# A change to a kernel

A Trainium2 kernel in raw Bass. Each change is traced through the code before it is run; then its result is given, and at the end why.

## The inputs

From the reference program:

~~~python
kernel_name = 'mk_recurrent_d1_jaxref_r4_3ddf59'
~~~

The reference program's inputs, by name, type and shape:

~~~text
L0_attn_hidden_states: float32 [4, 1024, 256]
L0_attn_attn_norm_w: float32 [256]
L0_attn_Wq: float32 [256, 1024]
L0_attn_Wk: float32 [256, 1024]
L0_attn_Wv: float32 [256, 1024]
L0_attn_Wo: float32 [1024, 256]
L0_attn_attn_out_norm_w: float32 [128]
L0_attn_mlp_norm_w: float32 [256]
L0_attn_Wgate: float32 [256, 1024]
L0_attn_Wup: float32 [256, 1024]
L0_attn_Wdown: float32 [1024, 256]
L0_ffn_w_gate: float32 [704, 256]
L0_ffn_w_up: float32 [704, 256]
L0_ffn_w_down: float32 [256, 704]
~~~

## The kernel

This version passes the check below. Parts that the changes do not touch are left out, as marked.

~~~python
from contextlib import ExitStack
import concourse.bass as bass
from concourse import mybir
ALU = mybir.AluOpType
ACT = mybir.ActivationFunctionType
AX_X = mybir.AxisListType.X
F32 = mybir.dt.float32
F32R = mybir.dt.float32r
U32 = mybir.dt.uint32
I32 = mybir.dt.int32
P = 128
BANK = 512
QUAD = 32
QUADS = P // QUAD
# ... lines 15 to 19 left out
HI, LO = 0, 1
# ... lines 21 to 29 left out
        self.tensor, self.at, self.width = tensor, 0, width
# ... lines 31 to 42 left out
def build(nc, x, attn_w, Wq, Wk, Wv, Wo, out_w, mlp_w, Wgate, Wup, Wdown, w_gate, w_up, w_down, out):
    batches, tokens, D = x.shape
    HD = Wq.shape[1]
    H = HD // P
    KD = D // P
# ... lines 48 to 54 left out
    CH = BANK // P
    TB = CH * P
    HALVES = tokens // TB
    BLOCKS = batches * HALVES
    STEPS = HALVES * H
# ... lines 60 to 62 left out
    WCOLS = KD * HD
# ... lines 64 to 66 left out
    x_blocks = x.rearrange("b (s c p) d -> (b s) p c d", p=P, c=CH)
# ... lines 68 to 70 left out
    kept_xq, kept_h2 = (nc.dram_tensor(name, (BLOCKS, QUADS, P, KD * CH * QUAD), F32).ap()
# ... lines 72 to 77 left out
    with ctx:
        def sb(name, shape, dt):
            return ctx.enter_context(nc.sbuf_tensor(name, shape, dt))
        def sem(name):
            return ctx.enter_context(nc.semaphore(name))
# ... lines 83 to 90 left out
        wq, wk, wv = (r[:, :].rearrange(proj, a=2, k=KD) for r in (r_q, r_k, r_v))
        wo = r_o[:, :].rearrange("p (a h n) -> p a h n", a=2, h=H)
# ... lines 93 to 109 left out
        nw_out = sb("nw_out", [P, 1], F32)
        eps = sb("eps", [P, 1], F32)
        warm = sb("warm", [P, 1], F32)
        WORK = 17500
        work = sb("work", [P, WORK], F32)
        one = Arena(work, WORK)
        x_in = one.cut(CH, D)
# ... lines 117 to 122 left out
        kT = one.cut(TB)
        not_yet = one.at
        k_tok = one.cut(CH, P)
        attn = one.cut(CH, P)
        oT = one.cut(CH, P)
        squares = one.cut(CH, P)
        squares16 = squares.rearrange("p c n -> p (c n)").bitcast(mybir.dt.bfloat16)\
            .rearrange("p (c d) -> p c d", c=CH)
        x2 = one.cut(CH, ROW)
        x2_end = one.at
        state = one.cut(CH - 1, P)
        carry = one.cut(H, P)
        assert one.at - not_yet >= 2 * WCOLS
# ... lines 136 to 147 stand in the diff
        w4_tile = one.cut(max(PIECE4))
        w4_scale = one.cut(3, max(PIECE4) // FP4_GROUP)
# ... lines 150 to 155 stand in the diff
        def by_quads(tile, k):
            return tile.rearrange("p (c k a t) -> p k c a t", c=CH, k=KD, a=QUADS)[:, k]
# ... lines 158 to 172 left out
        two.at = v_at
        raw_gate4 = two.cut(KD, N4)
        two.at = v_at + CH * BANK
# ... lines 176 to 179 left out
        xq_in = two.cut(CH * D)
# ... lines 181 to 184 left out
        two.at = qT_at
# ... lines 186 to 191 left out
        two.at = x2_end
# ... lines 193 to 195 left out
        two.at = 0
# ... lines 197 to 204 left out
        def split_product(pe, out_ap, weight, activation, kinds, first, last, skip=False):
            for n, (wp, ap) in enumerate(PRODUCTS):
# ... lines 207 to 209 left out
                done = pe.matmul(out_ap, a, b, start=first and n == 0, stop=last and n == 2,
                                 skip_group_check=skip)
            return done
        B_Q, B_K, B_V, B_SCORE, B_STATE, B_O, B_Y = 0, 1, 2, 3, 4, 5, 6
        B_TURN = B_V
# ... lines 215 to 229 stand in the diff
        x_rounded, xq_ready, xq_stored = sem("x_rounded"), sem("xq_turned"), sem("xq_stored")
        h2_ready, h2_turned, h2_stored = sem("h2_ready"), sem("h2_turned"), sem("h2_stored")
        x_loaded, xn_ready = sem("x_loaded"), sem("xn_ready")
        first_x = [sem(f"first_x_chunk{c}_loaded") for c in range(CH)]
# ... lines 234 to 239 left out
        k_done, k_ready = sem("k_done"), sem("k_ready")
        v_done, v_ready = sem("v_done"), sem("v_ready")
# ... lines 242 to 250 left out
        y_done, x2_summed, x2_sq_ready = sem("y_done"), sem("x2_summed"), sem("x2_sq_ready")
        x2_root_ready, x2_ready, x2_stored = sem("x2_root_ready"), sem("x2_ready"), sem("x2_stored")
        attn_cleared = sem("attn_cleared")
# ... lines 254 to 266 left out
        PIECES = len(PIECE_OF)
# ... lines 268 to 271 left out
        xq_loaded, h2_loaded, xb_loaded = sem("xq_loaded"), sem("h2_loaded"), sem("xb_loaded")
# ... lines 273 to 303 left out
        with nc.Block() as block:
            @block.sync
# ... lines 306 to 316 stand in the diff
                        sp.wait_ge(k_perm_ready, 1)
                    else:
# ... lines 319 to 332 left out
                def attention_transfers(b, j, first, final):
                    t0, n0 = b * STEPS, b * HALVES
# ... lines 335 to 339 left out
                    if h == 0:
                        sp.wait_ge(gu_ready, n + 1)
                        if n:
                            sp.wait_ge(xq_stored, 16 * n)
# ... lines 344 to 354 left out
                    if h == (CH if n == BLOCKS - 1 else H - 1):
                        if n + 2 < BLOCKS:
                            sp.wait_ge(x_rounded, n + 1)
# ... lines 358 to 371 stand in the diff
                          .then_inc(h2_stored, 16)
# ... lines 373 to 378 stand in the diff
                        sp.wait_ge(xq_ready, BLOCKS)
                        sp.dma_start(raw_down4[0], kept_w4[4]).then_inc(down4_loaded, 16)
                        sp.wait_ge(h2_turned, BLOCKS)
                        sp.dma_start(raw_down4[1], kept_w4[5]).then_inc(down4_loaded, 16)
                def load_piece(m, quads):
                    i, k = PIECE_OF[m]
                    for a in quads:
                        rows = w4_tile[a * QUAD:(a + 1) * QUAD, 0:PIECE4[m]]
                        if i < 2:
                            w = (w_gate, w_up)[i].rearrange("(b p) d -> p b d", p=QUAD)
                            at = k * P + a * QUAD
# ... lines 390 to 394 left out
                        for f in range(T4 // 2):
                            at = (k * T4 // 2 + f) * P + a * QUAD
                            if at >= N4:
                                at -= REST4
                            sp.dma_start(rows[:, f], w[:, :, at:at + QUAD]).then_inc(piece_loaded, 16)
                def load_turned(to, quads, done_sem):
                    for q in range(QUADS):
# ... lines 402 to 407 stand in the diff
                    for j in range(ROLL, STEPS):
                        attention_transfers(b, j, False, False)
                    for j in range(ROLL):
                        attention_transfers(b + 1, j, False, False)
                for j in range(ROLL, STEPS):
                    attention_transfers(batches - 1, j, False, True)
                sp.wait_ge(o_done, batches * STEPS)
                sp.wait_ge(h2_stored, 16 * 2)
                load_turned(h2_in, kept_h2[0], h2_loaded)
# ... lines 417 to 434 left out
                for n in range(BLOCKS):
                    exchange4(n * CH)
                    if n == 0:
                        sp.wait_ge(wdown_ready, 2)
                        sp.dma_start(xb, x_blocks[0]).then_inc(xb_loaded, 16)
# ... lines 440 to 444 left out
                    if n == 0:
                        sp.dma_start(x2b, kept[0][:, :, 0:D]).then_inc(xb_loaded, 16)
                    else:
                        sp.wait_ge(res_ready, n)
                        sp.dma_start(out_blocks[n - 1], res).then_inc(out_stored, 16)
                        sp.dma_start(xb, x_blocks[n]).then_inc(xb_loaded, 16)
                        if n == BLOCKS - 1:
                            sp.wait_ge(x2_stored, 16 * (BLOCKS + 1))
                        sp.dma_start(x2b, kept[n][:, :, 0:D]).then_inc(xb_loaded, 16)
# ... lines 454 to 466 left out
                for i, (c0, c1) in enumerate(((0, CH - 1), (CH - 1, CH))):
                    sp.wait_ge(res_ready, BLOCKS + i)
                    sp.dma_start(out_blocks[BLOCKS - 1][:, c0:c1, :], res[:, c0:c1, :]).then_inc(out_stored, 16)
# ... lines 470 to 473 left out
            def _(pool):
# ... lines 475 to 481 left out
                pool.affine_select(out=causal[:, :, :], in_=causal[:, :, :], compare_op=ALU.is_ge, fill=0.0,
# ... lines 483 to 489 stand in the diff
                    pool.wait_ge(sum_read, n + 2)
                    for c in range(CH):
                        pool.wait_ge(g4_ready, n * CH + c + 2)
                        pool.tensor_tensor(res[:, c, :], res[:, c, :], g4[:, c, :], ALU.mult).then_inc(product_ready, 1)
# ... lines 494 to 499 left out
            def _(pe):
# ... lines 501 to 544 left out
                pe.wait_ge(w_ready, 1)
                for k in range(KD):
                    pe.wait_ge(hT_hi, k + 1)
                    for wp in (HI, LO):
                        pe.matmul(ps[:, B_K, :], wk[:, wp, k, 0:P], hT[:, 0, HI, k, :], start=k == 0 and wp == HI,
                                  stop=False)
                for k in range(KD):
                    pe.wait_ge(hT_ready, k + 1)
                    done = pe.matmul(ps[:, B_K, :], wk[:, HI, k, 0:P], hT[:, 0, LO, k, :], start=False,
                                     stop=k == KD - 1)
                done.then_inc(k_done, 1)
                pe.wait_ge(w_ready, 2)
                project(wq, B_Q, 0, 0, q_done)
# ... lines 558 to 564 stand in the diff
                        m = n * 2 * CH + 2 * c + e
                        gate_bank, up_bank = banks4(n, c, e)
                        both = ((wgate4, gate_bank, gate4_done), (wup4, up_bank, up4_done))
                        for w, bank, done_sem in [both[i] for i in networks]:
                            if w is wgate4:
                                if (c, e) == (0, 0):
                                    pe.wait_ge(xT_ready, n * TURNS + KD)
                                if m > 1:
                                    pe.wait_ge(s_gate4_ready, m)
                            elif n == 0 and c == 0:
                                if e:
                                    pe.wait_ge(o_norm_ready, batches * STEPS)
                            elif n == 0 and c == 1:
                                pe.wait_ge(h4_ready, 2)
                                pe.wait_ge(x2_summed, BLOCKS + 1)
                            else:
                                pe.wait_ge(h4_ready, m - 1)
                            for k in range(KD):
                                done = split_product(pe, ps[:, bank, 0:HALF4],
                                                     lambda a: w[:, a, k, e * HALF4:(e + 1) * HALF4],
                                                     lambda a: xqT[:, a, k, c * P:(c + 1) * P],
                                                     "activation stationary", k == 0, k == KD - 1)
                            done.then_inc(done_sem, 1)
                def score_and_project(b, j, final):
                    t0, n0 = b * STEPS, b * HALVES
# ... lines 590 to 592 left out
                    ahead = not (final and s == HALVES - 1)
                    pe.wait_ge(k_ready, t0 + j + 1)
                    pe.wait_ge(q_ready, t0 + j + 1)
# ... lines 596 to 599 left out
                    if h == CH and ahead:
# ... lines 601 to 605 left out
                    if final and last:
                        pe.wait_ge(w4_ready, 2 * KD)
# ... lines 608 to 615 stand in the diff
                def attend(b, j, first, final):
                    t0, n0 = b * STEPS, b * HALVES
                    h, s = j % H, j // H
                    ahead = not (final and s == HALVES - 1)
                    half, hv = h // CH, (h % CH) * P
                    pe.wait_ge(k_tok_ready, t0 + j + 1)
# ... lines 622 to 625 left out
                                         v_sb[:, half, c, hv:hv + P], start=True, stop=True)
                    done.then_inc(ds_done, 1)
# ... lines 628 to 633 stand in the diff
                    pe.wait_ge(attn_ready, t0 + j + 1)
                    if not first or j:
                        pe.wait_ge(o_norm_ready, t0 + j)
# ... lines 637 to 643 left out
                        done = pe.matmul(ps[:, B_O, c * P:(c + 1) * P], qT[:, j % 2, c * P:(c + 1) * P], before,
                                         start=False, stop=True, skip_group_check=True)
# ... lines 646 to 653 stand in the diff
                for j in range(ROLL):
                    score_and_project(0, j, False)
                    attend(0, j, True, False)
                score_and_project(0, ROLL, False)
                for b in range(batches - 1):
                    for j in range(ROLL, STEPS):
                        attend(b, j, False, False)
                        if j < STEPS - 1:
# ... lines 662 to 722 left out
                def last_down4():
                    for f in range(T4):
                        if f in (0, FIRST4):
                            pe.wait_ge(hq_hi, LAST4 + (1 if f == 0 else 2))
                        parts = (HI, LO) if f < FULL4 else (HI,)
                        for a in parts:
                            pe.matmul(ps[:, B_GATE, 0:D], hqT[:, HI, f, :], wdown4[:, a, f, :],
                                      start=f == 0 and a == HI, stop=False)
                    for f in range(T4):
                        if f in (0, FIRST4):
                            pe.wait_ge(hqT_ready, LAST4 + (1 if f == 0 else 2))
                        done = pe.matmul(ps[:, B_GATE, 0:D], hqT[:, LO, f, :], wdown4[:, HI if f < FULL4 else LO, f, :],
                                         start=False, stop=f == T4 - 1)
                    done.then_inc(out4_done, 1)
# ... lines 737 to 744 stand in the diff
                gate_up(0, 0)
                out_projection(H - 1, batches * STEPS)
                def networks(n, final):
                    for c in range(CH):
                        if c:
                            gate_up4(n, c)
# ... lines 751 to 770 left out
            def _(act):
                def chunks(t):
                    return t.rearrange("p (c n) -> p c n", c=CH)
                def normed_h(parity, value):
                    act.wait_ge(xn_ready, value)
# ... lines 776 to 779 left out
                def turned_hi(k, parity, value, banks=H_BANKS):
                    act.wait_ge(h_turned, value)
                    act.activation(hT[:, parity, HI, k, :], ps[:, banks[k], :], ACT.Copy,
                                   scale=nw_attn[:, k:k + 1]).then_inc(hT_hi, 1)
# ... lines 784 to 786 left out
                def copy_q(value, slot):
                    act.wait_ge(q_done, value)
                    act.activation(qT[:, slot, :], ps[:, B_Q, :], ACT.Copy).then_inc(q_ready, 1)
# ... lines 790 to 796 stand in the diff
                def copy_v(value, half, c, bank=B_V):
                    act.wait_ge(v_done, value)
                    act.activation(v_sb[:, half, c, :], ps[:, bank, :], ACT.Copy).then_inc(v_ready, 1)
                def o_hi(value):
                    act.wait_ge(oT_ready, value)
                    act.activation(onT[:, HI, :], oT.rearrange("p c n -> p (c n)"), ACT.Copy).then_inc(onT_hi, 1)
                def last_o_hi(value):
                    act.wait_ge(o_turned, value)
                    act.activation(onT[:, HI, :], ps[:, B_TURN, :], ACT.Copy).then_inc(onT_hi, 1)
                def o_root(value):
# ... lines 807 to 812 left out
                    act.activation(small[:, OR, :], small[:, OS, :], ACT.Sqrt, scale=1.0 / P, bias=eps[:, 0:1])\
                       .then_inc(o_root_ready, 1)
                    act.activation(small[:, OA, :], small[:, OS, :], ACT.Identity, scale=1.0 / P, bias=eps[:, 0:1])\
                       .then_inc(o_arg_ready, 1)
# ... lines 817 to 823 stand in the diff
                    act.wait_ge(x2_summed, value)
                    for c in range(CH):
                        done = act.activation(squares16[:, c, :], x2[:, c, 0:D], ACT.Square,
                                              accum_out=small[:, XS, c:c + 1])
                    done.then_inc(x2_sq_ready, 1)
                def x2_root(value):
                    act.wait_ge(x2_sq_ready, value)
                    act.activation(small[:, XR, :], small[:, XS, :], ACT.Sqrt, scale=1.0 / D, bias=eps[:, 0:1])\
                       .then_inc(x2_root_ready, 1)
                def normed_h2(value, to):
                    act.wait_ge(x2_ready, value)
                    if value <= BLOCKS:
                        act.wait_ge(xn_ready, min(value + 1, BLOCKS))
# ... lines 837 to 843 left out
                def xT_hi_of(n, turns):
                    for r in turns:
                        to, loaded, src, read = (xqT, xq_loaded, xq_in, (up4_done, n * 2 * CH)) if r < KD else \
                                                (h2T, h2_loaded, h2_in, (up_done, n * FT))
                        k = r % KD
                        if k == 0:
                            act.wait_ge(loaded, 16 * QUADS * (n + 1))
                            if n:
                                act.wait_ge(*read)
                            elif r == 0:
                                act.wait_ge(k_done, batches * STEPS)
                        act.activation(as_tokens(to[:, HI, k, :]), landed(src, k), ACT.Copy)\
                           .then_inc(xT_hi, 1)
                def weights4_hi(m, turned_piece):
                    act.wait_ge(piece_ready, m + 1)
                    to = halves4(m, HI)
                    if PIECE_OF[m][0] == 2:
                        turned_piece = turned_piece.rearrange("p (f n) -> p f n", n=D)
                    act.activation(to, turned_piece, ACT.Copy).then_inc(w4_hi, 1)
# ... lines 863 to 870 stand in the diff
                    act.activation(r_gate_up[:, HI, :, s, b * PIECE:(b + 1) * PIECE], gu_piece, ACT.Copy,
                                   scale=nw_mlp[:, s:s + 1])\
                       .then_inc(gu_hi, 1)
                for j, nw in enumerate((attn_w, mlp_w)):
                    act.dma_start((nw_attn, nw_mlp)[j][:, :], nw.rearrange("(k p) -> p k", p=P),
                                  allow_slow_non_contiguous=True).then_inc(s_nw, 16)
                act.dma_start(nw_out[:, :], out_w.rearrange("(p a) -> p a", a=1)).then_inc(s_nw, 16)
# ... lines 878 to 881 left out
                for c in range(DVE_CENTRES, CH):
                    done = act.activation(h_sb[:, c, :], x_in[:, c, :], ACT.Identity, bias=small[:, XS, c:c + 1])
                    done.then_inc(centred_by_act, 1)
                weight_hi(0)
                weight_hi(1)
                act.wait_ge(s_nw, 48)
# ... lines 888 to 901 stand in the diff
                    h, s = j % H, j // H
                    last = j == STEPS - 1
                    ahead = not (final and s == HALVES - 1)
                    if final and last:
                        act.wait_ge(k_turned, 1)
                        act.wait_ge(ds_done, t0 + j)
# ... lines 908 to 924 stand in the diff
                        x2_squares(n0 + s + 1)
                        x2_root(n0 + s + 1)
                    if h == CH - 1 and ahead:
# ... lines 928 to 933 left out
                    if final and j == STEPS - LAG:
                        act.wait_ge(w4_loaded, 16 * KD)
                        act.wait_ge(k_tok_ready, t0 + j + 1)
# ... lines 937 to 943 stand in the diff
                        for k in range(2):
                            weights4_hi(4 + k, raw_down4[k])
                        last_o_hi(LAG)
                    o_root(t0 + j + 1)
                    if h == 0 and ahead:
                        ln_sqrt(n0 + s + 2)
                    if h == 2 and ahead:
# ... lines 951 to 967 left out
                def hmT_hi(n, f):
                    act.wait_ge(hm_ready, n * FT + f + 1)
                    act.activation(hmT[:, f % 2, HI, :], hm, ACT.Copy).then_inc(hm_hi, 1)
# ... lines 971 to 986 left out
                def gate_out(m, bank=B_OUT4):
# ... lines 988 to 990 left out
                    act.activation(g4[:, m % CH, :], ps[:, bank, 0:D], ACT.Silu).then_inc(g4_ready, 1)
# ... lines 992 to 996 left out
                def wdown_hi_of(i):
# ... lines 998 to 1000 left out
                    act.activation(wdown[:, HI, part, :], raw_wdown[:, part, :], ACT.Copy).then_inc(wdown_hi, 1)
# ... lines 1002 to 1041 left out
            def _(dve):
# ... lines 1043 to 1053 left out
                def ln_stats(parity, n, mine):
                    if n:
                        dve.wait_ge(x_loaded, 16 * n)
# ... lines 1057 to 1069 left out
                def ln_roots(parity, n, mine):
                    dve.wait_ge(ln_root_ready, n + 1)
                    y, u = ln[:, LNY, :, :], ln[:, LNU, :, :]
                    settled(dve.reciprocal(y, ln[:, LNR, :, :]), mine)
                    settled(dve.tensor_tensor(u, y, y, ALU.mult), mine)
                    settled(dve.scalar_tensor_tensor(u, u, -0.5, ln[:, LNA, :, :], ALU.mult, ALU.mult), mine)
                    settled(dve.scalar_tensor_tensor(ln_factor[:, parity, :, :], u, 1.5, y, ALU.add, ALU.mult), mine)
                def rms_factor(parity, mine):
                    u = ln[:, LNU, 0, :]
                    settled(dve.tensor_tensor(u, ln_factor[:, parity, 0, :], ln_factor[:, parity, 1, :], ALU.mult), mine)
                    settled(dve.tensor_tensor(small[:, HR, :], u, ln[:, LNA, 0, :], ALU.mult), mine)
                def normalize(parity):
# ... lines 1082 to 1084 left out
                    done.then_inc(xn_ready, 1)
# ... lines 1086 to 1090 left out
                def o_lo(value):
                    dve.wait_ge(onT_hi, value)
                    dve.tensor_tensor(onT[:, LO, :], oT.rearrange("p c n -> p (c n)"), onT[:, HI, :].bitcast(F32),
                                      ALU.subtract).then_inc(onT_ready, 1)
# ... lines 1095 to 1098 left out
                def residual(parity, value):
                    dve.wait_ge(y_done, value)
                    dve.wait_ge(x2_stored, value * 16)
                    dve.tensor_tensor(x2[:, :, 0:D], ps[:, B_Y:B_Y + 2, :].rearrange("p a (c d) -> p (a c) d", d=D),
                                      xn[:, parity, :, :], ALU.add).then_inc(x2_summed, 1)
                def x2_factor(value, mine):
                    dve.wait_ge(x2_root_ready, value)
                    settled(dve.tensor_scalar(small[:, XA, :], small[:, XS, :], 1.0 / D, EPS, ALU.mult, ALU.add), mine)
                    inverse_root(XA, XR, x2[:, :, D], mine)
                    dve.sem_inc(x2_ready, 1)
                def weight_lo(i):
# ... lines 1110 to 1121 stand in the diff
                    dve.scalar_tensor_tensor(lo, gu_piece, nw_mlp[:, s:s + 1], hi.bitcast(F32),
                                             ALU.mult, ALU.subtract).then_inc(gu_ready, 1)
# ... lines 1124 to 1127 left out
                def fp4_max(data, scale, mine):
                    settled(dve.tensor_reduce(scale[:, 0, :], groups_of(data), AX_X, ALU.max, apply_absolute_value=True),
                            mine)
                def fp4_scales(data, to, scale, mine):
                    m, s_, r = (scale[:, i, :] for i in range(3))
# ... lines 1133 to 1149 left out
                dve.tensor_scalar(small[:, XS, :], mv[:, 0, :, 0], -1.0, None, ALU.mult).then_inc(minus_mean, 1)
# ... lines 1151 to 1169 left out
                def early_extras(b, j, mine):
                    h, s = j % H, j // H
                    n = b * HALVES + s
                    ahead, rounds_piece, final = n < BLOCKS - 1, 1 <= n <= PIECES, n == BLOCKS - 1
                    x_of_block = xn[:, s, :, :].rearrange("p c d -> p (c d)")
                    if rounds_piece:
                        piece, scale, grid_w = w4_of(n - 1)
# ... lines 1177 to 1189 stand in the diff
                        dve.transpose(h_flat[:, 0:PIECE4[n - 1]].rearrange("p (b t) -> p b t", t=QUAD),
                                      piece.rearrange("p (b t) -> p b t", t=QUAD)).then_inc(piece_ready, 1)
# ... lines 1192 to 1214 left out
                def late_extras(b, j, mine):
                    h, s = j % H, j // H
                    n = b * HALVES + s
                    ahead, rounds_piece, final = n < BLOCKS - 1, 1 <= n <= PIECES, n == BLOCKS - 1
                    x_of_block = xn[:, s, :, :].rearrange("p c d -> p (c d)")
                    if rounds_piece:
                        piece, scale, grid_w = w4_of(n - 1)
                    if h == 0 and ahead:
                        ln_stats(1 - s, n + 1, mine)
                    if h == (0 if final else CH):
# ... lines 1225 to 1230 stand in the diff
                        fp4_add(piece, grid_w, mine)
                    if h == 2 and ahead:
                        normalize(1 - s)
                    if h == CH - 1 and ahead:
                        turned_lo(0, 1 - s, n * KD + KD + 1)
                        turned_lo(1, 1 - s, n * KD + KD + 2)
                    if h == CH - 1 and rounds_piece:
                        settled(fp4_scaled(piece, scale), mine)
# ... lines 1239 to 1249 left out
                    if h == CH + 1 and final:
                        dve.wait_ge(xq_stored, 16 * n + 16)
# ... lines 1252 to 1256 left out
                    if h == CH + 3 and n < PIECES:
                        piece, scale, grid_w = w4_of(n)
# ... lines 1259 to 1261 left out
                def weights4_lo(m, turned_piece):
                    i, k = PIECE_OF[m]
                    dve.wait_ge(w4_hi, m + 1)
                    hi, lo = halves4(m, HI), halves4(m, LO)
                    if i == 2:
                        turned_piece = turned_piece.rearrange("p (f n) -> p f n", n=D)
                    if m < PIECES - 1:
                        dve.tensor_tensor(lo, turned_piece, hi.bitcast(F32), ALU.subtract).then_inc(w4_ready, 1)
# ... lines 1270 to 1277 left out
                    dve.tensor_tensor(hi[high, last, :], turned_piece[high, last, :], hi[high, last, :].bitcast(F32),
                                      ALU.subtract).then_inc(w4_ready, 1)
                def turn_o():
                    dve.transpose(oT.rearrange("p c (a d) -> p c a d", a=QUADS), o_landed).then_inc(oT_ready, 1)
                for i in range(3, W_OUT):
                    weight_lo(i)
                dve.wait_ge(attn_cleared, 1)
                def attention(b, j, first, final, mine):
                    t0, n0 = b * STEPS, b * HALVES
                    h, s = j % H, j // H
                    n = n0 + s
                    ahead = not (final and s == HALVES - 1)
# ... lines 1290 to 1302 stand in the diff
                    elif not first or j >= LAG:
                        o_lo(t0 + j - 1)
                    dve.wait_ge(ds_done, t0 + j + 1)
# ... lines 1306 to 1319 left out
                    dve.wait_ge(o_root_ready, t0 + j + 1)
                    inverse_root(OA, OR, small[:, RO, :], mine, (o_arg_ready, t0 + j + 1))
                    factor = small[:, RO, :]
                    if final and j >= PLAIN:
                        if j == PLAIN:
                            dve.wait_ge(moved_out, 16 * (t0 + j + 2))
                        else:
                            dve.wait_ge(o_turned, j - PLAIN)
                        dve.tensor_tensor(o_plain, ps[:, B_O, :].rearrange("p (c n) -> p c n", c=CH),
                                          factor.rearrange("p (c n) -> p c n", n=1).to_broadcast([P, CH, P]),
                                          ALU.mult).then_inc(o_norm_ready, 1)
                    else:
                        dve.wait_ge(moved_out, 16 * (t0 + j + 2))
                        dve.tensor_tensor(o_perm, ps[:, B_O, :].rearrange("p (c a d) -> p c a d", c=CH, a=QUADS),
                                          factor.rearrange("p (c a d) -> p c a d", a=1, d=1)
                                          .to_broadcast([P, CH, QUADS, QUAD]), ALU.mult).then_inc(o_norm_ready, 1)
# ... lines 1336 to 1387 left out
                def mlp_product(n, f):
                    dve.wait_ge(up_done, n * FT + f + 1)
                    dve.wait_ge(s_gate_ready, n * FT + f + 1)
                    dve.tensor_tensor(hm, ps[:, B_UP, :], s_gate, ALU.mult).then_inc(hm_ready, 1)
# ... lines 1392 to 1395 left out
                def product4(n, c, e):
# ... lines 1397 to 1399 left out
                    dve.tensor_tensor(h4[:, c % 2, e * HALF4:(e + 1) * HALF4], ps[:, banks4(n, c, e)[1], 0:HALF4],
                                      s_gate4[:, e, :], ALU.mult).then_inc(h4_ready, 1)
                def hq_lo(m):
                    dve.wait_ge(hq_hi, m + 1)
                    landing, to = hq_homes(m)
                    dve.tensor_tensor(to[:, LO, :, :].rearrange("p f (a t) -> p f a t", t=QUAD), turned4_sb(landing),
                                      to[:, HI, :, :].rearrange("p f (a t) -> p f a t", t=QUAD).bitcast(F32),
                                      ALU.subtract).then_inc(hqT_ready, 1)
                def last_hq_lo():
                    for i, (bank, f0, f1) in enumerate(((B_TURN4, 0, FIRST4), (B_OUT4, FIRST4, T4))):
                        dve.wait_ge(hq_hi, LAST4 + i + 1)
                        dve.tensor_tensor(hqT[:, LO, f0:f1, :],
                                          ps[:, bank, 0:(f1 - f0) * P].rearrange("p (f n) -> p f n", n=P),
                                          hqT[:, HI, f0:f1, :].bitcast(F32), ALU.subtract).then_inc(hqT_ready, 1)
# ... lines 1414 to 1420 left out
                def wdown_lo(i):
                    dve.wait_ge(wdown_hi, i + 1)
                    part = slice(i * FT // 2, (i + 1) * FT // 2)
                    dve.tensor_tensor(wdown[:, LO, part, :], raw_wdown[:, part, :], wdown[:, HI, part, :].bitcast(F32),
                                      ALU.subtract).then_inc(wdown_ready, 1)
                DVE_BLOCK = CH * (SCALE_STEPS + ROUND_STEPS)
                def networks(n, final):
                    mine = Tally(n * DVE_BLOCK)
                    for c in range(CH):
# ... lines 1430 to 1462 left out
                        if (n, c) == (2, 0):
                            dve.wait_ge(h2_ready, BLOCKS + 1)
                            dve.wait_ge(o_turned, STEPS - PLAIN - 1)
# ... lines 1466 to 1499 left out
def kernel(**inputs):
# ... lines 1501 to 1506 left out
    for name in _INS:
        a = _np.ascontiguousarray(inputs[name])
        arrays[f"in_{name}"] = a
        args.append(nc.dram_tensor(f"in_{name}", a.shape, _mybir.dt.from_np(a.dtype), kind="ExternalInput").ap())
    shape = inputs[_INS[0]].shape
    args.append(nc.dram_tensor("out_0", shape, _mybir.dt.float32, kind="ExternalOutput").ap())
# ... lines 1513 to 1515 left out
~~~

## The check

Each version is built for the chip and then run in the instruction-level simulator with its race detector on. The run must end, and the outputs must be finite and agree with the reference within bounds. A version can fail by a data race, a semaphore race, a deadlock, NaN or inf, wrong values, a read of memory that it has not written, or a refusal by the build. The simulator fills memory that was never written with NaN and refuses most reads of bytes that still belong to an earlier tile.

## Change 1, to the kernel above

~~~diff
--- before.py
+++ after.py
@@ -136,12 +136,12 @@
         v_at = CH * D
         raw_w = [work[:, at:at + WCOLS].rearrange("p (k n) -> p k n", k=KD)
                  for at in (v_at, v_at + WCOLS, not_yet)]
-        raw_w.append(work[:, not_yet + WCOLS:not_yet + 2 * WCOLS].rearrange("p (h n) -> p h n", h=H))
         stats = one.cut(CH, 6)
         mv = one.cut(2, CH, 2)
         ln = one.cut(4, 2, CH)
         ln_factor = one.cut(2, 2, CH)
         small = one.cut(12, CH)
+        out_at = one.at
         xq_new = one.cut(CH * D)
         x_scale = one.cut(3, CH * GX)
         down4_at = one.at
@@ -150,6 +150,8 @@
         grid_x = x_in.rearrange("p c d -> p (c d)")
         h_flat = h_sb.rearrange("p c d -> p (c d)")
         assert one.at - down4_at >= N4P and max(PIECE4) <= CH * D
+        assert one.at - out_at >= WCOLS
+        raw_out = work[:, out_at:out_at + WCOLS].rearrange("p (h n) -> p h n", h=H)
         leaving = one.cut(QUADS, 2, CH * QUAD)
         arriving = r_gate4[:, 0:2 * TB].bitcast(F32).rearrange("p (a i x) -> p a i x", a=QUADS, i=2)
         gu_piece = h_flat[:, 0:2 * PIECE].rearrange("p (i n) -> p i n", i=2)
@@ -215,15 +217,15 @@
         H_BANKS, FIRST_H_BANKS = (B_K, B_SCORE), (B_STATE, B_SCORE)
         LAG, ROLL = 2, 3
         PLAIN = STEPS - LAG - 1
-        WARM = 6
+        WARM = 4
         DVE_CENTRES = 1
         FIRST_V_BANKS = (B_O, B_STATE, B_TURN, B_Y)
         s_nw = sem("norm_weights_loaded")
         FIRST = 2 * P
-        w_parts = [(1, 0, FIRST), (0, 0, FIRST), (2, 0, BANK), (1, FIRST, HD), (0, FIRST, HD), (2, BANK, HD), (3, 0, D)]
+        w_parts = [(1, 0, FIRST), (0, 0, FIRST), (2, 0, BANK), (1, FIRST, HD), (0, FIRST, HD), (2, BANK, HD)]
         W_OUT = 6
-        projections = ((Wq, wq), (Wk, wk), (Wv, wv), (Wo, wo))
-        w_loaded = [sem(f"weight_part{i}_loaded") for i in range(len(w_parts))]
+        projections = ((Wq, wq), (Wk, wk), (Wv, wv))
+        w_loaded = [sem(f"weight_part{i}_loaded") for i in range(len(w_parts) + 1)]
         w_hi, w_ready = sem("weight_hi_done"), sem("weight_ready")
         gu_loaded, gu_hi, gu_ready = sem("wgate_up_loaded"), sem("wgate_up_hi"), sem("wgate_up_ready")
         piece_loaded, piece_ready, piece_stored = sem("piece_loaded"), sem("piece_turned"), sem("piece_stored")
@@ -306,11 +308,12 @@
             def _(sp):
                 for c in range(CH):
                     sp.dma_start(x_in[:, c, :], x_blocks[0][:, c, :]).then_inc(first_x[c], 16)
-                for i, (n, c0, c1) in enumerate(w_parts):
+                def load_weight(i):
+                    n, c0, c1 = w_parts[i]
                     w = projections[n][0].rearrange("(k p) n -> p k n", p=P)
                     sp.dma_start(raw_w[n][:, :, c0:c1], w[:, :, c0:c1]).then_inc(w_loaded[i], 16)
-                sp.wait_ge(xn_ready, 1)
-                sp.dma_start(x_in, x_blocks[1]).then_inc(x_loaded, 16)
+                for i in range(W_OUT):
+                    load_weight(i)
                 def exchange(value, o=None, turned_o=None, again=True):
                     if not again:
                         sp.wait_ge(leaving_clear, 1)
@@ -358,14 +361,15 @@
                             sp.dma_start(x_in, x_blocks[n + 2]).then_inc(x_loaded, 16)
                         sp.wait_ge(xq_ready, n + 1)
                         sp.dma_start(kept_xq[n].rearrange("a p x -> p a x"), in_quads(h_flat)).then_inc(xq_stored, 16)
-                    if final and j == STEPS - CH + 1:
+                    if final and j == STEPS - CH - 1:
+                        sp.wait_ge(xq_stored, 16)
+                        sp.wait_ge(x2_summed, BLOCKS)
+                        load_turned(xq_in, kept_xq[0], xq_loaded)
+                    if final and j == STEPS - CH:
                         sp.wait_ge(piece_stored, 16 * (PIECES - 2))
                         sp.wait_ge(o_done, b * STEPS + STEPS - CH)
                         for k in range(KD):
                             sp.dma_start(raw_gate4[:, k, :], kept_w4[2 + k]).then_inc(w4_loaded, 16)
-                        sp.wait_ge(xq_stored, 16)
-                        sp.wait_ge(x2_summed, BLOCKS)
-                        load_turned(xq_in, kept_xq[0], xq_loaded)
                     if h == CH + 1:
                         sp.wait_ge(h2_turned, n + 1)
                         sp.dma_start(kept_h2[(n + BLOCKS - 1) % BLOCKS].rearrange("a p x -> p a x"), in_quads(h_flat))\
@@ -373,6 +377,8 @@
                     if h in (CH + 1, CH + 2) and n < PIECES:
                         if n:
                             sp.wait_ge(piece_ready, n)
+                        else:
+                            sp.wait_ge(w_ready, W_OUT + 2)
                         load_piece(n, range(QUADS // 2) if h == CH + 1 else range(QUADS // 2, QUADS))
                     if final and j == STEPS - LAG:
                         sp.wait_ge(piece_stored, 16 * (PIECES - 2))
@@ -402,6 +408,9 @@
                         sp.dma_start(in_quads(to)[q * QUAD:(q + 1) * QUAD],
                                      quads[q].rearrange("(b p) x -> p b x", b=QUADS)).then_inc(done_sem, 16)
                 exchange(1, again=False)
+                sp.dma_start(raw_out, Wo.rearrange("(h p) n -> p h n", p=P)).then_inc(w_loaded[W_OUT], 16)
+                sp.wait_ge(xn_ready, 1)
+                sp.dma_start(x_in, x_blocks[1]).then_inc(x_loaded, 16)
                 for j in range(ROLL):
                     attention_transfers(0, j, True, False)
                 for b in range(batches - 1):
@@ -483,7 +492,6 @@
                                    base=0, pattern=[[0, 1], [1, P]], channel_multiplier=-1).then_inc(s_const, 1)
                 pool.wait_ge(w_ready, W_OUT)
                 pool.memset(attn, 0.0).then_inc(attn_cleared, 1)
-                pool.wait_ge(w_ready, len(w_parts))
                 pool.memset(x2, 0.0).then_inc(x2_summed, 1)
                 pool.sem_inc(product_ready, 1)
                 for n in range(BLOCKS - 1):
@@ -558,7 +566,6 @@
                 pe.wait_ge(w_ready, 3)
                 for c in range(CH):
                     values(0, c, 0, FIRST_V_BANKS[c])
-                pe.wait_ge(w_ready, W_OUT)
                 pe.wait_ge(q_ready, 1)
                 def gate_up4(n, c, halves=(0, 1), networks=(0, 1)):
                     for e in halves:
@@ -608,8 +615,14 @@
                         gate_up4(0, 0, (0,), (0,))
                     else:
                         pe.wait_ge(k_perm_ready, t0 + j + 1)
+                        if (b, j) == (0, 0):
+                            pe.wait_ge(w_ready, 4)
                         project(wk, B_K, h_next, s_next, k_done)
+                        if (b, j) == (0, 0):
+                            pe.wait_ge(w_ready, 5)
                         project(wq, B_Q, h_next, s_next, q_done)
+                        if (b, j) == (0, 0):
+                            pe.wait_ge(w_ready, W_OUT)
                     pe.wait_ge(v_ready, min(CH, STEPS - j) + t0 + j if final else t0 + j + CH)
                     if ahead or h < CH:
                         values(*((1, h, s) if h < CH else (0, h - CH, 1 - s)))
@@ -628,6 +641,7 @@
                     if h == CH - 1 and ahead:
                         pe.wait_ge(h_ready, n0 + s + 1)
                         pe.wait_ge(k_perm_ready, t0 + j + 2)
+                        pe.wait_ge(k_ready, t0 + j + 2)
                         turn_h(0)
                         pe.wait_ge(attn_ready, t0 + j + 1)
                         turn_h(1)
@@ -646,8 +660,9 @@
                     done.then_inc(o_done, 1)
                     if not first or j >= LAG:
                         if (j - LAG) % H == 0:
-                            pe.wait_ge(w_ready, len(w_parts))
                             pe.wait_ge(x2_summed, n0 + s + 1)
+                        if first and j - LAG in (0, CH):
+                            pe.wait_ge(w_ready, W_OUT + 1 + (j - LAG) // CH)
                         out_projection((j - LAG) % H, t0 + j - 1)
                     if final and j > PLAIN:
                         turn_o(t0 + j)
@@ -737,8 +752,9 @@
                 pe.wait_ge(attn_ready, batches * STEPS)
                 pe.wait_ge(state_ready, batches * UPDATES)
                 gate_up4(0, 0, (0,), (1,))
+                gate_up4(0, 0, (1,), (0,))
                 out_projection(H - 2, batches * STEPS - 1)
-                gate_up4(0, 0, (1,))
+                gate_up4(0, 0, (1,), (1,))
                 turn_o(batches * STEPS)
                 pe.wait_ge(gu_ready, BLOCKS + 1)
                 pe.wait_ge(s_gate4_ready, 2)
@@ -790,7 +806,8 @@
                 def copy_k(value):
                     act.wait_ge(k_done, value)
                     act.activation(kT, ps[:, B_K, :], ACT.Copy).then_inc(k_ready, 1)
-                def permute_k():
+                def permute_k(value):
+                    act.wait_ge(k_done, value)
                     act.activation(k_perm,
                                    ps[:, B_K, :].rearrange("p (c b t) -> p c b t", b=QUADS, t=QUAD), ACT.Copy)\
                        .then_inc(k_perm_ready, 1)
@@ -817,7 +834,7 @@
                 def first_state(value, before):
                     act.wait_ge(ds_done, value)
                     if before == 0:
-                        act.wait_ge(w_ready, len(w_parts))
+                        act.wait_ge(attn_cleared, 1)
                     act.wait_ge(state_ready, before)
                     act.activation(state[:, 0, :], ps[:, B_STATE, 0:P], ACT.Copy).then_inc(state_ready, 1)
                 def x2_squares(value):
@@ -863,8 +880,11 @@
                 def weight_hi(i):
                     n, c0, c1 = w_parts[i]
                     act.wait_ge(w_loaded[i], 16)
-                    scale = nw_out[:, 0:1] if n == 3 else 1.0
-                    act.activation(projections[n][1][:, HI, :, c0:c1], raw_w[n][:, :, c0:c1], ACT.Copy, scale=scale)\
+                    act.activation(projections[n][1][:, HI, :, c0:c1], raw_w[n][:, :, c0:c1], ACT.Copy).then_inc(w_hi, 1)
+                def weight_out_hi(i):
+                    act.wait_ge(w_loaded[W_OUT], 16)
+                    heads = slice(i * CH, (i + 1) * CH)
+                    act.activation(wo[:, HI, heads, :], raw_out[:, heads, :], ACT.Copy, scale=nw_out[:, 0:1])\
                        .then_inc(w_hi, 1)
                 def wgate_up_hi(b, s):
                     act.wait_ge(gu_loaded, 32 * (b * HALVES + s) + 32)
@@ -888,14 +908,15 @@
                 turned_hi(0, 0, 1, FIRST_H_BANKS)
                 turned_hi(1, 0, 2, FIRST_H_BANKS)
                 weight_hi(2)
+                permute_k(1)
+                copy_k(1)
                 weight_hi(3)
-                copy_k(1)
-                permute_k()
-                for i in range(4, len(w_parts)):
-                    weight_hi(i)
                 copy_q(1, 0)
-                act.wait_ge(w_ready, 5)
-                for c in range(CH):
+                weight_hi(4)
+                act.wait_ge(w_ready, 4)
+                copy_v(1, 0, 0, FIRST_V_BANKS[0])
+                weight_hi(5)
+                for c in range(1, CH):
                     copy_v(c + 1, 0, c, FIRST_V_BANKS[c])
                 def attention(b, j, first, final):
                     t0, n0 = b * STEPS, b * HALVES
@@ -908,17 +929,23 @@
                         act.activation(k_tok, chunks(ps[:, B_K, :]), ACT.Copy).then_inc(k_tok_ready, 1)
                         last_o_hi(1)
                     else:
-                        copy_k(t0 + j + 2)
                         if not (final and j == STEPS - LAG):
                             act.wait_ge(moved_out, 16 * (t0 + j + 1))
-                            permute_k()
+                            permute_k(t0 + j + 2)
+                        copy_k(t0 + j + 2)
+                        if final and j == STEPS - LAG:
+                            xT_hi_of(0, range(KD))
                         if not first or j >= LAG:
                             o_hi(t0 + j - 1)
                         copy_q(t0 + j + 2, (j + 1) % 2)
                     if ahead or h < CH:
+                        if (b, j) == (0, 0):
+                            act.wait_ge(w_ready, 5)
                         copy_v(t0 + j + CH + 1, *((1, h) if h < CH else (0, h - CH)))
                     if s == 0:
                         first_state(t0 + j + 1, b * UPDATES + updates_before(j))
+                    if first and j < 2:
+                        weight_out_hi(j)
                     if h == 1:
                         wgate_up_hi(b, s)
                     if h == 2:
@@ -937,7 +964,6 @@
                         act.wait_ge(oT_ready, t0 + j - 1)
                         for k in range(KD):
                             weights4_hi(2 + k, raw_gate4[:, k, :])
-                        xT_hi_of(0, range(KD))
                     if final and last:
                         act.wait_ge(down4_loaded, 32)
                         act.wait_ge(q_done, batches * STEPS)
@@ -1110,12 +1136,12 @@
                     n, c0, c1 = w_parts[i]
                     dve.wait_ge(w_hi, i + 1)
                     hi, lo = (projections[n][1][:, part, :, c0:c1] for part in (HI, LO))
-                    if n == 3:
-                        done = dve.scalar_tensor_tensor(lo, raw_w[n][:, :, c0:c1], nw_out[:, 0:1], hi.bitcast(F32),
-                                                        ALU.mult, ALU.subtract)
-                    else:
-                        done = dve.tensor_tensor(lo, raw_w[n][:, :, c0:c1], hi.bitcast(F32), ALU.subtract)
-                    done.then_inc(w_ready, 1)
+                    dve.tensor_tensor(lo, raw_w[n][:, :, c0:c1], hi.bitcast(F32), ALU.subtract).then_inc(w_ready, 1)
+                def weight_out_lo(i):
+                    dve.wait_ge(w_hi, W_OUT + i + 1)
+                    heads = slice(i * CH, (i + 1) * CH)
+                    dve.scalar_tensor_tensor(wo[:, LO, heads, :], raw_out[:, heads, :], nw_out[:, 0:1],
+                                             wo[:, HI, heads, :].bitcast(F32), ALU.mult, ALU.subtract).then_inc(w_ready, 1)
                 def wgate_up_lo(b, s):
                     dve.wait_ge(gu_hi, b * HALVES + s + 1)
                     hi, lo = (r_gate_up[:, part, :, s, b * PIECE:(b + 1) * PIECE] for part in (HI, LO))
@@ -1177,13 +1203,8 @@
                     if h == 0 and rounds_piece:
                         dve.wait_ge(xq_ready, n)
                         fp4_grid(piece, grid_w, mine)
-                    if h == 1 and ahead:
-                        ln_roots(1 - s, n + 1, mine)
-                        rms_factor(1 - s, mine)
                     if h == 2 and n:
                         residual(1 - s, n)
-                    if h == 3:
-                        x2_factor(n + 1, mine)
                     if h == 3 and rounds_piece:
                         fp4_add(piece, grid_w, mine, ALU.subtract)
                     if h == CH and rounds_piece:
@@ -1225,6 +1246,8 @@
                         if n:
                             dve.wait_ge(xq_ready, n)
                         fp4_scales(x_of_block, xq_new, x_scale, mine)
+                    if n == 0 and h in (1, 2):
+                        weight_out_lo(h - 1)
                     if h == 1:
                         wgate_up_lo(b, s)
                     if h == 1 and rounds_piece:
@@ -1290,13 +1313,15 @@
                     dve.wait_ge(scores_done, t0 + j + 1)
                     dve.copy_predicated(attn, causal[:, :, :].bitcast(I32).to_broadcast([P, CH, P]),
                                         ps[:, B_SCORE, :].rearrange("p (c n) -> p c n", c=CH)).then_inc(attn_ready, 1)
+                    if h == 1 and ahead:
+                        ln_roots(1 - s, n + 1, mine)
+                        rms_factor(1 - s, mine)
+                    if h == 3:
+                        x2_factor(n + 1, mine)
                     if not (final and j == STEPS - 1):
                         turn_k(t0 + j + 1)
                         if not first or j >= LAG:
                             turn_o()
-                    if first and j == 0:
-                        weight_lo(W_OUT)
-                        dve.wait_ge(w_ready, len(w_parts))
                     early_extras(b, j, mine)
                     if final and j == STEPS - 1:
                         last_o_lo(t0 + j - 1)
~~~

### Trace

**1. Hunks, in the diff's order.**
- Arena: `raw_w[3]` goes. `raw_out` becomes WCOLS words of `work` from `out_at`, over `xq_new`, `x_scale`, `w4_tile` and `w4_scale`. One assert is added.
- Constants: WARM is 4. `w_parts` keeps six entries. `w_loaded` has one semaphore more than `w_parts`.
- sync: only the six parts load at first. The Wo load and the `x_blocks[1]` load move after `exchange(1, again=False)`. The `xq_in` load moves to step STEPS-CH-1 and the `raw_gate4` load to STEPS-CH. The first `load_piece` waits for `w_ready` W_OUT+2.
- pool: the wait before the `x2` memset goes.
- PE: the single wait for W_OUT is split into 4, 5 and W_OUT in step (0,0). `turn_h` gains a `k_ready` wait. The output projection waits for 7, at j = 2. Part of `gate_up4(0,0)` moves earlier.
- ACT: `permute_k` waits on `k_done`. `first_state` waits on `attn_cleared`. `weight_out_hi` is new. The first weight halves and `copy_v` calls are reordered, with `w_ready` 5 lowered to 4. `xT_hi_of(0, …)` moves earlier.
- DVE: `weight_out_lo` is new. `ln_roots`, `rms_factor` and `x2_factor` move earlier in the step.

**2. Does `raw_out` collide with anything?** The printed uses fit H = 8, D = 256 and KD = 2, so HD = 1024, WCOLS = 2048, and `CH * D` = 1024. `out_at` lies beyond `not_yet + 2 * WCOLS`, because the older assert covers everything up to `carry`. `raw_w[2]` is therefore clear of it. The writer is the Wo DMA, and `weight_out_hi` waits for `w_loaded[W_OUT]` at 16. `weight_out_lo` then waits for `w_hi` 7 and 8. Later writers include `fp4_max` into `x_scale`, `fp4_scales` into `xq_new` and the DMA into `w4_tile`. For a non-final block the first comes at h = CH, on the same DVE queue after `weight_out_lo` at h = 1 and 2, with the `settled` waits of `x2_factor` at h = 3 between them. The DMA waits for `w_ready` 8. Both readers have finished by then, since ACT's reads precede `w_hi`. This aliasing closes. The new assert needs PIECE4, whose definition is left out; the assert itself states the requirement.

**3. Counts of `w_hi` and `w_ready`.** ACT issues parts 0 to 5 and then two Wo halves, so `w_hi` reaches 8. DVE issues its parts in order, with parts 3 to 5 in `for i in range(3, W_OUT): weight_lo(i)`, followed by the two halves at j = 1 and 2. `w_ready` reaches 8. `out_projection(0)` first runs in `attend` at j = 2 and needs 7, given by DVE at j = 1. Head 4 comes at j = 6 and needs 8, given at j = 2. No cycle appears here. Pool still waits for W_OUT before clearing `attn`, which lies in the `not_yet` region. `x2` has left the raw-weight regions, so the removed pool wait no longer has a reader to protect.

**4. PE weight waits.** Step (0,0) projects K for the next head: columns 128 to 255, then later heads from 256. Part 3 gives `w_ready` 4, and part 4 (Wq, columns 256 to 1023) gives 5. Values for the second half use part 5, which gives 6. The three waits match the order Wk, Wq, Wv.

**5. First `copy_v` calls on ACT.** New lines:
`weight_hi(4)`, `act.wait_ge(w_ready, 4)`, `copy_v(1, 0, 0, FIRST_V_BANKS[0])`, `weight_hi(5)`, then `for c in range(1, CH): copy_v(c + 1, 0, c, …)`.
Which bytes does `v_sb[:, 0, c, :]` occupy? `v_at = CH * D` is where `x_in` ends, and `raw_w[0]` starts there. The cut of `v_sb` is in lines 117 to 122, left out. Printed evidence fixes the half: `raw_gate4` is cut at `v_at` and loaded after `o_done` reaches `b * STEPS + STEPS - CH`, which is the moment heads 0 to 3, the readers of half 0, have finished. `two.at = v_at + CH * BANK` steps over exactly one half. The older code also held all these copies behind `w_ready` 5. Half 0 is thus words 1024 to 3071, the bytes of `raw_w[0]`, and half 1 is those of `raw_w[1]`.

**6. Which count frees `raw_w[0]`?** `raw_w[0]` holds Wq, as index 0 of `projections`. Its parts are 1 and 4: `(0, 0, FIRST)` and `(0, FIRST, HD)`. The last read of part 4 is DVE's `weight_lo(4)`:
`dve.tensor_tensor(lo, raw_w[n][:, :, c0:c1], hi.bitcast(F32), ALU.subtract).then_inc(w_ready, 1)`.
That is the fifth increment. A wait for 4 covers parts 0 to 3 only, so it frees Wk's `raw_w[1]`, not Wq's.

**7. Bytes.** Part 4 reads columns 256 to 1023 of both k rows: words 1280 to 2047 and 2304 to 3071. `v_sb[:, 0, 0, :]` is written at 1024 to 1535, so words 1280 to 1535 overlap. Chunk 1 writes 1536 to 2047, and chunks 2 and 3 write 2048 to 3071, overlapping as well.

**8. Can another edge order them?** `copy_v` also waits for `v_done`. PE produces the first values after `pe.wait_ge(w_ready, 3)`, so `v_done` implies nothing about part 4. `weight_hi(4)` precedes the write on ACT, and `weight_lo(4)` waits for `w_hi` 5. That orders the DVE read after ACT's read, in the wrong direction to protect DVE from ACT's next write. `weight_hi(5)` waits only for its DMA. The first wait for 5 on ACT is `if (b, j) == (0, 0): act.wait_ge(w_ready, 5)`, after all four half-0 copies, and it guards half 1, which needed only 4. The engines have independent streams, and the Trainium skill's architecture page says they synchronize only through semaphores. The suspicion stands: an ACT write and a DVE read of the same words are unordered.

**9. The other moves, briefly.** `xT_hi_of(0, range(KD))` now follows `copy_k(t0 + STEPS)`, which waits for the same final `k_done`, and its load is issued earlier, so no cycle shows. The `xq_in` cut follows left-out lines 176 to 179, so its new load time cannot be checked for overlap. `permute_k` before `copy_k` keeps an explicit `k_done` wait, and `turn_h` gains the `k_ready` wait that the swapped order calls for. `x2_factor(n + 1)` at h = 3 still waits for `x2_root_ready`; ACT's root calls are partly left out.

**10. Weighing.** The earliest fault is in the opening section: the lowered wait lets ACT overwrite Wq's staging words while DVE may still form the low half from them. If the read lost, the Wq low half would also be wrong, but the missing order exists on every schedule. A main dependence on an unseen line is the cut of `v_sb`, which the `raw_gate4` placement and the former wait for 5 both support. The forecast is a data race on `work` between `copy_v` and `weight_lo(4)`.

Verdict before the run: it fails with a data race (chance of passing: 12 in 100).

### Result

The version failed with a data race.

~~~text
RaceCondition: Single-core race (core 0)
WRITE(work) without proper synchronization with prior op READ(work) which is DVE instruction #31, but this WRITE is only synchronized with DVE instructions through #30.
Prior Instruction I-10778 : DVE TensorTensor wait:S[weight_hi_done]>=5 out=[dt.float32r@r_q_set+2304:[[4096, 128], [1024, 2], [1, 768]]] in=[dt.float32@work_set+1280:[[17500, 128], [1024, 2], [1, 768]], dt.float32@r_q_set+256:[[4096, 128], [1024, 2], [1, 768]]] op=AluOpType.subtract  update:S[weight_ready]++1
Current Instruction I-8558 : ACT Activation wait:S[v_done]>=1 out=[dt.float32@work_set+1024:[[17500, 128], [1, 512]]] in=[dt.float32@ps_set+2560:[[4096, 128], [1, 512]], 0, 1, 0] func=ActivationFunctionType.Copy  update:S[v_ready]++1
~~~

## Trying a fix

Steps 5 to 8 found it: the ACT write at `work` 1024 is `copy_v(1, 0, 0, …)`, ordered only through DVE #30, while DVE #31 is `weight_lo(4)`, reading from 1280. Its increment is the fifth of `w_ready`, so the lowered wait must count 5.

~~~diff
--- before.py
+++ after.py
@@ -914,5 +914,5 @@
                 copy_q(1, 0)
                 weight_hi(4)
-                act.wait_ge(w_ready, 4)
+                act.wait_ge(w_ready, 5)
                 copy_v(1, 0, 0, FIRST_V_BANKS[0])
                 weight_hi(5)
~~~

Count 5 arrives only after `weight_lo(4)` has read Wq's staging words, and ACT's queue order extends the wait to all four copies. No cycle arises: `weight_hi(4)` stands before the wait and `weight_lo(4)` needs only `w_hi` 5; `weight_lo(5)` comes later. Half 1 lies over Wk, already freed. The remaining risk is a hidden second fault, chiefly the earlier `xq_in` load, whose placement rests on left-out lines. Chance of passing: 80 in 100.

The patched version passed the check.

The pass confirms that count 5 is enough here. The patch cures the fault: `copy_v` now follows the read by `weight_lo(4)`. It gives up the lowered count and the overlap of chunk 0's copy with that read, but keeps that copy ahead of `weight_hi(5)`. The later ACT wait for 5 in step (0,0) now adds no order. "Half 1 lies over Wk" rests on the left-out cut of `v_sb`. The patched version was not run on a chip.

## Why change 1 failed

The rule comes from the code: a count of `w_ready` frees only the parts counted so far. The original kernel had the same overlap but waited for 5 before every first `copy_v`.

The result on a chip could be wrong: the Trainium skill's architecture page says engines synchronize only through semaphores, so ACT may overwrite Wq words before DVE forms their low part. Not run.

The trace in hindsight. The forecast was right, and steps 6 and 7 decided it. Step 5 inferred the place of `v_sb` from `raw_gate4`, because its cut is left out; the message's write at `work_set+1024` settles that doubt for chunk 0 of half 0. Step 8's remark that ACT's first wait for 5 comes after all four half-0 copies pointed at the repair. The doubts of step 9 about the `xq_in` cut and the partly left-out root calls concern lines that the patched version keeps, and it passed the check.

To carry over. When a semaphore wait is lowered so that a buffer laid over staging memory can be written sooner, match the new count to the last reader of the exact bytes underneath, not to the number of parts loaded.
